# A change to a kernel

A Trainium2 kernel in raw Bass for eight cores. Each change is traced through the code before it is run; then its result is given, and at the end why.

## The inputs

The reference program's inputs, by name, type and shape, before any split over the cores:

~~~text
L0_attn_hidden_states: float32 [1, 1024, 256]
L0_attn_W_qkvz: float32 [256, 12288]
L0_attn_W_ba: float32 [256, 64]
L0_attn_conv_w: float32 [8192, 4]
L0_attn_dt_bias: float32 [32]
L0_attn_A_log: float32 [32]
L0_attn_norm_weight: float32 [128]
L0_attn_W_out: float32 [4096, 256]
L0_ffn_w_router: float32 [256, 16]
L0_ffn_we1: float32 [16, 256, 128]
L0_ffn_we3: float32 [16, 256, 128]
L0_ffn_we2: float32 [16, 128, 256]
L0_ffn_ws1: float32 [256, 512]
L0_ffn_ws3: float32 [256, 512]
L0_ffn_ws2: float32 [512, 256]
L0_c: float32 [1, 256]
L0_wmod: float32 [256, 1536]
~~~

## The kernel

This version passes the check below. Parts that the changes do not touch are left out, as marked.

~~~python
import numpy as np
import concourse.bass as bass
from concourse import mybir
from contextlib import ExitStack
F32 = mybir.dt.float32
F32R = mybir.dt.float32r
ALU = mybir.AluOpType
ACT = mybir.ActivationFunctionType
AX = mybir.AxisListType
CORES = 8
T, D = 1024, 256
C = 128
NC = T // C
OWN = NC - 1
KT = D // 128
NP = 16
# ... lines 17 to 19 left out
TAPS = 4
# ... lines 21 to 23 left out
HB = 64
BB = 16
QB = 2 * BB
NB = C // BB
UG = 8
NU = 2 * NC
SLOTS = 100
PE_SLOTS = {
# ... lines 32 to 38 stand in the diff
}
# ... lines 40 to 64 stand in the diff
FIRST = ("gate_rows", "decays_turned", "products_turned", "exps", "decay", "gates", "residual_gates", "softplus", "beta",
         "products", "tables")
def order(slots):
    parts = [(n * SLOTS + at, n, i, name, j) for n in range(NP) for i, (name, ats) in enumerate(slots.items())
             if n == 0 or name not in FIRST for j, at in enumerate(ats)]
# ... lines 70 to 85 stand in the diff
    with ctx:
        def sb(name, shape, dtype=F32):
            return ctx.enter_context(nc.sbuf_tensor(name, shape, dtype))
        def sem(name):
            return ctx.enter_context(nc.semaphore(name))
        def counted(name, per):
            return Count(sem(name), per)
        cst = sb("cst", [128, C_N])
# ... lines 94 to 108 left out
        sq_k = sb("sq_k", [128, NC, C])
        lt = sb("lt", [128, NU, C])
        am = [sb(f"am{i}", [128, NU, C]) for i in range(2)]
# ... lines 112 to 117 left out
        xd = sb("xd", [128, NU, QB])
        xt = sb("xt", [128, NU, HB])
        xc = sb("xc", [128, NU, QB])
        yc = sb("yc", [128, NU, HB])
        xf = sb("xf", [128, NU, C])
# ... lines 123 to 131 left out
        nk = [sb(f"nk{i}", [128, 5, NC]) for i in range(3)]
        sj = sb("sj", [128, 2, NC])
# ... lines 134 to 139 left out
        shift = sb("shift", [128, KT, NC])
# ... lines 141 to 146 left out
        A_RING, I_RING, KSB, GRB, OB = bank[0:2], bank[2:5], bank[5], bank[6], bank[7]
        ident = cst[:, C_ID:C_ID + 128]
        ones = cst[:, C_ONE:C_ONE + 1]
        def bc(ap, shape):
            return ap.broadcast_to(shape)
        flags = {}
        def flag(name):
            if name not in flags:
                flags[name] = sem(name)
            return flags[name]
        steps = {}
        def link(eng, name, ins):
            steps[name] = steps.get(name, 0) + 1
            ins.then_inc(flag(name), 1)
            eng.wait_ge(flag(name), steps[name])
# ... lines 162 to 165 left out
        split = counted("weights_split", 1)
        hi_ready = counted("weights_rounded", 1)
        full = {part: counted(f"{part}_filled", len(PE_SLOTS[part])) for part in A_PARTS + I_PARTS}
        k_copied, v0_copied, v1_copied = (counted(f"{w}_copied", 2) for w in ("keys", "first_values", "second_values"))
        qz_done = counted("query_and_gate_copied", 1)
# ... lines 171 to 173 left out
        k_conv, q_conv, v_conv = (counted("key_conv", 1), counted("query_conv", 1),
                                  [counted(f"value_conv{h}", 1) for h in range(2)])
        k_silu, q_silu = counted("key_silu", 1), counted("query_silu", 1)
        v_silu = [counted(f"value_silu{h}", 1) for h in range(2)]
        sqk_ready, sqq_ready = counted("key_squares", 1), counted("query_squares", 1)
        nk_ready, nq_ready = counted("key_norms", 1), counted("query_norm", 1)
        inv_norm = counted("inverse_norms_ready", 1)
        sj_ready = counted("key_factors_ready", 1)
# ... lines 182 to 199 stand in the diff
        gr_full, st_ready = counted("state_step_full", 2 * OWN), counted("state_ready", 2 * OWN)
        xr_full, u_ready, qs_full, pu_full, pu_copied = (counted(w, 1) for w in (
            "u_full", "u_ready", "query_state_full", "query_u_full", "query_u_copied"))
# ... lines 203 to 209 stand in the diff
        for parts, ring in ((A_PARTS, A_RING), (I_PARTS, I_RING)):
            fills = [fill for fill in order(PE_SLOTS) if fill[1] in parts]
            for i, fill in enumerate(fills):
# ... lines 213 to 269 left out
        block = ctx.enter_context(nc.Block())
        @block.sync
        def _(sp):
# ... lines 273 to 278 left out
            sp.dma_start(cst[:, :], consts).then_inc(flag("consts_loaded"), 16)
            sp.dma_start(vld[:, :], valid).then_inc(flag("valid_loaded"), 16)
            sp.dma_start(wba_sb, w_ba.rearrange("(k p) m -> p k m", p=128)).then_inc(flag("wba_loaded"), 16)
            sp.dma_start(dtb, bc(dt_bias.unsqueeze(0), [128, NH])).then_inc(flag("gates_loaded"), 16)
            sp.dma_start(alg, bc(a_log.unsqueeze(0), [128, NH])).then_inc(flag("gates_loaded"), 16)
            for i, slot in enumerate((2, 5)):
                sp.dma_start(wgate_sb[:, :, i * D:(i + 1) * D], wm_v[:, :, slot, :]).then_inc(flag("wgate_loaded"), 16)
            sp.dma_start(nw[:, :], norm_w.unsqueeze(1)).then_inc(flag("nw_loaded"), 16)
            def weights(n):
                par = n % 2
                split.need(sp, n - 2, 1)
                full["qz"].need(sp, n - 2, 1)
                sp.dma_start(wq[par][:, :, :], w_v[:, :, n * PW:(n + 1) * PW]).then_inc(w_in[par].sem, 16)
                k_conv.need(sp, n - 2, 1)
                q_conv.need(sp, n - 2, 1)
                v_conv[0].need(sp, n - 2, 1)
                v_conv[1].need(sp, n - 2, 1)
                sp.dma_start(cw[par][:, 0:1, :], cw_v[:, NP + n:NP + n + 1, :]).then_inc(cw_in[par].sem, 16)
# ... lines 297 to 303 stand in the diff
            def out_weights(n):
# ... lines 305 to 311 stand in the diff
                                 am[n % 2][BB * b:BB * (b + 1), :, BB * b:BB * (b + 1)]).then_inc(blocks_stored.sem, 16)
            def load_blocks(n):
                blocks_stored.need(sp, n, blocks_stored.per)
                base.need(sp, n - 2, base.per)
                sp.dma_start(nt[n % 2][:, :, :].rearrange("p i t -> p (i t)"),
                             d_blocks[n % 2].rearrange("u b i t -> (u b) (i t)")).then_inc(blocks_in.sem, 16)
            def store_inverses(n):
                base.need(sp, n, base.per)
                xd_in.need(sp, n - 2, xd_in.per)
                sp.dma_start(d_inverses[n % 2].rearrange("u b i t -> (u b) (i t)"),
# ... lines 322 to 329 stand in the diff
                    at = BB * (b % 2)
                    sp.dma_start(xd[BB * b:BB * (b + 1), :, at:at + BB],
                                 d_inverses[n % 2, :, b].rearrange("u i t -> i u t")).then_inc(xd_in.sem, 16)
# ... lines 333 to 340 left out
            sp.dma_start(lastb, bc(d_last.rearrange("h c -> (h c)").unsqueeze(0), [128, NH * NC])).then_inc(
# ... lines 342 to 351 left out
            ks_full.need(sp, NP - 2, 2 * OWN)
            sp.dma_start(x_own, x_v[:, OWN, :]).then_inc(flag("own_loaded"), 16)
            qz_done.need(sp, NP - 1, 1)
            q_conv.need(sp, NP - 1, 1)
# ... lines 356 to 362 stand in the diff
                sp.dma_start(e_w1[i], e1[:, i * QE:(i + 1) * QE]).then_inc(flag(f"w_loaded_experts{i // 2}"), 16)
            v_conv[1].need(sp, NP - 1, 1)
            v_silu[0].need(sp, NP - 1, 1)
            for i in range(2, 4):
                sp.dma_start(e_w3[i], e3[:, i * QE:(i + 1) * QE]).then_inc(flag("w_loaded_experts1"), 16)
            full["vt"].need(sp, NP - 1, 4)
            k_silu.need(sp, NP - 1, 1)
# ... lines 370 to 383 left out
        PE = nc.tensor
        @block.tensor
        def _(pe):
            pe.wait_ge(flag("wmod_loaded"), 64)
            pe.wait_ge(flag("silu_c"), 1)
            for j in range(4):
                for h in range(2):
                    for k in range(KT):
                        at = j * D + 128 * h
# ... lines 393 to 412 left out
            def fill(n, part, j=0):
                held = before[n, part, j]
                if held is not None:
                    read = drained[held[1]]
                    read.need(pe, held[0], (held[2] + 1) * read.per // full[held[1]].per)
                return bank_of(n, part, j)
            def project(b, col, q):
                parts = [(w, h, k) for w, h in ((w_hi, h_hi), (w_hi, h_lo), (w_lo, h_hi)) for k in range(KT)]
                for i, (w, h, k) in enumerate(parts):
# ... lines 422 to 436 stand in the diff
                    pe.wait_ge(flag("silu_c_spread"), 1)
                    pe.wait_ge(flag("wgate_loaded"), 32)
                    for j in range(2):
                        for k in range(KT):
                            last = PE.matmul(GATEB[:, D * j:D * (j + 1)], scb[:, k, :],
                                             wgate_sb[:, k, j * D:(j + 1) * D], start=(k == 0), stop=(k == KT - 1))
                    last.then_inc(flag("gate_rows"), 1)
# ... lines 444 to 457 left out
                elif name in ("k", "v0", "v1"):
                    b = fill(n, name, j)
                    split.need(pe, n, 1)
                    if n == 0:
                        pe.wait_ge(flag("h_split"), 2)
                    project(b, {"k": KCOL, "v0": VCOL, "v1": VCOL + 128}[name], j).then_inc(full[name].sem, 1)
                elif name == "nk":
# ... lines 465 to 471 stand in the diff
                    k_silu.need(pe, n, 1)
                    for i in range(4):
                        c = 4 * j + i
                        last = PE.matmul(b[:, C * i:C * (i + 1)], keys[:, c, :], keys[:, c, :], start=True, stop=True)
                    last.then_inc(full["kk"].sem, 1)
                elif name == "qz":
# ... lines 478 to 485 left out
                    last.then_inc(full["qz"].sem, 1)
                elif name == "kq":
# ... lines 488 to 491 left out
                    PE.matmul(b[:, C:C + 1], sq_q[:, :], ones, start=True, stop=True).then_inc(full["kq"].sem, 1)
                elif name == "vt":
# ... lines 494 to 496 left out
                    for i in range(4):
                        c, h = 2 * j + i // 2, i % 2
                        last = PE.transpose(b[:, C * i:C * (i + 1)], vT[:, h, C * c:C * (c + 1)], ident)
                    last.then_inc(full["vt"].sem, 1)
                elif name == "y0":
# ... lines 502 to 511 stand in the diff
                        last = PE.transpose(b[:, C * i:C * (i + 1)], keys[:, 4 * j + i, :], ident)
# ... lines 513 to 536 stand in the diff
                                         start=True, stop=True)
                    last.then_inc(full["z"].sem, 1)
                elif name == "t":
                    b = fill(n, name, j)
# ... lines 541 to 551 stand in the diff
                    b = fill(n, name, j)
                    km_done.need(pe, n, 4)
                    t_done.need(pe, n, j // 2 + 1)
                    for i in range(4):
                        u = 4 * j + i
                        last = PE.matmul(b[:, C * i:C * (i + 1)], xf[:, u, :], km[:, u, :], start=True, stop=True)
                    last.then_inc(full["g"].sem, 1)
                elif name == "xo":
# ... lines 560 to 563 left out
                    last.then_inc(full["xo"].sem, 1)
# ... lines 565 to 578 left out
                elif name == "ks":
# ... lines 580 to 582 left out
                    for h in range(2):
                        st_ready.need(pe, n, 2 * (c - 1) + h + 1)
                        PE.matmul(KSB[:, C * h:C * (h + 1)], keys[:, c, :], st[:, h, :], start=True, stop=True).then_inc(
# ... lines 586 to 643 left out
            def down(t):
# ... lines 645 to 647 left out
                PE.matmul(bank[6 + t % 2][:, 0:D], gT[:, t % 4, :], expert(t)[2], start=True, stop=True).then_inc(
# ... lines 649 to 655 left out
        def _(act):
            A = nc.scalar.activation
            act.wait_ge(flag("c_loaded"), 16)
            A(scT, cT, ACT.Silu).then_inc(flag("silu_c"), 1)
            act.wait_ge(flag("mods_stored"), 1)
            for c in range(NC):
                act.wait_ge(flag("rows_turned0"), KT * (c // 4) + 1)
                A(hT[:, 0, C * c:C * (c + 1)], bank[c // 4][:, C * (c % 4):C * (c % 4 + 1)], ACT.Identity,
                  bias=shift[:, 0, c:c + 1], scale=modc[:, 2:3]).then_inc(flag("hT_ready0"), 1)
            act.wait_ge(flag("hT_ready0"), NC)
            A(h_hi[:, 0, :], hT[:, 0, :], ACT.Copy).then_inc(flag("h_rounded"), 1)
            act.wait_ge(flag("hT_ready1"), NC)
# ... lines 668 to 675 stand in the diff
            def part(n, name, j):
                if name == "exps":
                    act.wait_ge(flag("neg_abs_ready"), 1)
                    A(tmp[2], tmp[1], ACT.Exp).then_inc(flag("exp_ready"), 1)
                    act.wait_ge(flag("gates_loaded"), 32)
                    A(tmp[6][:, 0:NH], alg, ACT.Exp).then_inc(flag("exp_ready"), 1)
                    act.wait_ge(flag("b_copied"), 1)
                    A(tmp[7], tmp[5], ACT.Exp, scale=-1.0).then_inc(flag("exp_ready"), 1)
                elif name == "decay":
                    act.wait_ge(flag("g_ready"), 1)
                    A(tmp[3], tmp[4], ACT.Exp, scale=-1.0).then_inc(flag("alpha_ready"), 1)
                elif name == "round":
# ... lines 688 to 691 left out
                    A(w_hi[:, :, :], wq[n % 2][:, :, KCOL:ZCOL], ACT.Copy).then_inc(hi_ready.sem, 1)
                elif name in ("k", "v0", "v1"):
# ... lines 694 to 702 left out
                    A(xpad[t][:, 3 + 512 * j:3 + 512 * (j + 1)], b, ACT.Copy)
                    A(cacc[t][:, 512 * j:512 * (j + 1)], b, ACT.Copy,
                      scale=cw[n % 2][:, tap, TAPS - 1:TAPS]).then_inc(copied.sem, 1)
                elif name == "k_silu":
                    ks_full.need(act, n - 3, 2 * OWN)
                    k_conv.need(act, n, 1)
                    A(kT[n % 3][:, :, :].rearrange("p a b -> p (a b)"), cacc[0][:, :], ACT.Silu).then_inc(k_silu.sem, 1)
                elif name == "k_square":
# ... lines 711 to 727 stand in the diff
                    q_silu.need(act, n - 1, 1)
                    A(xq[:, :], b[:, 0:QT], ACT.Copy)
                    A(cq[:, :], b[:, TAPS - 1:QT], ACT.Copy, scale=cw[n % 2][:, 1, TAPS - 1:TAPS])
                    o2_ready.need(act, n - 3, 1)
                    A(sz[n % 3][:, :, :].rearrange("p a b -> p (a b)"), b[:, 256:512], ACT.Silu).then_inc(qz_done.sem, 1)
                elif name == "q_silu":
                    qs_full.need(act, n - 3, 1)
                    q_conv.need(act, n, 1)
                    A(qT[n % 3][:, :], cq[:, :], ACT.Silu).then_inc(q_silu.sem, 1)
                elif name == "q_square":
                    q_silu.need(act, n, 1)
                    full["kq"].need(act, n - 1, 1)
                    A(sq_q[:, :], qT[n % 3][:, :], ACT.Square).then_inc(sqq_ready.sem, 1)
                elif name in ("v0_silu", "v1_silu"):
# ... lines 742 to 744 left out
                    A(vT[:, h, :], cacc[1 + h][:, :], ACT.Silu).then_inc(v_silu[h].sem, 1)
                elif name == "vt":
# ... lines 747 to 751 left out
                    for i in range(2):
                        c = 2 * j + i
                        last = A(vp[n % 2][:, c, :, :].rearrange("p a b -> p (a b)"), b[:, 256 * i:256 * (i + 1)], ACT.Copy,
                                 scale=nk[n % 3][:, 3, c:c + 1])
                    last.then_inc(vp_done.sem, 1)
                elif name == "kt":
# ... lines 758 to 760 left out
                    full["g"].need(act, n - 1, 4)
                    q, h = j // 2, j % 2
                    b = filled(n, name, q)
                    for i in range(4):
                        c = 4 * q + i
# ... lines 766 to 795 stand in the diff
                    A(gk[n % 2][:, 4 * j:4 * j + 4, :].rearrange("p a b -> p (a b)"), b[:, :], ACT.Copy).then_inc(g_done.sem, 1)
                elif name == "xo":
                    xr_full.need(act, n - 1, 1)
                    b = filled(n, name)
                    A(xo[:, :, :].rearrange("p a b -> p (a b)"), b[:, 0:2 * C], ACT.Copy).then_inc(xo_done.sem, 1)
                elif name == "u":
# ... lines 802 to 805 left out
                    A(uu[:, :, :].rearrange("p a b -> p (a b)"), OB[:, 0:256], ACT.Copy).then_inc(u_ready.sem, 1)
                elif name == "o1":
                    pu_full.need(act, n, 1)
                    o2_ready.need(act, n - 1, 1)
                    A(o1[:, :, :].rearrange("p a b -> p (a b)"), OB[:, 0:256], ACT.Copy).then_inc(pu_copied.sem, 1)
# ... lines 811 to 823 left out
                elif name == "ogt":
# ... lines 825 to 827 left out
                    A(ogt[:, :, :].rearrange("p a b -> p (a b)"), OB[:, 0:256], ACT.Copy, scale=nw[:, :]).then_inc(
# ... lines 829 to 832 left out
            for k in range(KT):
                A(h2[:, k, :], bank[0][:, 128 * k:128 * (k + 1)], ACT.Identity, bias=modc[:, 4 + k:5 + k],
                  scale=modc[:, 6 + k:7 + k]).then_inc(flag("h2_ready"), 1)
            act.wait_ge(flag("logits_shifted"), 1)
            A(pv[:, 0:NE], lg, ACT.Exp).then_inc(flag("exp_logits"), 1)
# ... lines 838 to 842 left out
        V = nc.vector
        @block.vector
        def _(dve):
# ... lines 846 to 907 left out
            def group(g):
                return slice(UG * g, UG * (g + 1))
            def filled(n, name, j=0):
                full[name].need(dve, n, j + 1)
                return bank_of(n, name, j)
            def part(n, name, j):
                norms, taps = nk[n % 3], cw[n % 2]
# ... lines 915 to 932 left out
                elif name == "softplus":
# ... lines 934 to 944 left out
                    else:
# ... lines 946 to 948 left out
                        V.tensor_tensor(gg.rearrange("p (c h) -> p c h", c=NC), aa.rearrange("p (c h) -> p c h", c=NC),
                                        bc(tmp[6][:, 0:NH].unsqueeze(1), [128, NC, NH]), ALU.mult).then_inc(flag("g_ready"), 1)
# ... lines 951 to 968 left out
                elif name == "tables":
# ... lines 970 to 974 left out
                    V.tensor_copy(table(1), lastb.rearrange("p (g r c) -> p g r c", g=NP, r=2)).then_inc(
# ... lines 976 to 978 left out
                elif name == "k_conv":
# ... lines 980 to 983 left out
                    V.scalar_tensor_tensor(out=cacc[0][:, :], in0=xpad[0][:, j:j + T], scalar=taps[:, 0, j:j + 1],
                                           in1=cacc[0][:, :], op0=ALU.mult, op1=ALU.add).then_inc(
                                               (k_tap if j < TAPS - 2 else k_conv).sem, 1)
                elif name == "nk":
                    if j == 0:
# ... lines 989 to 1001 stand in the diff
                            dve.wait_ge(flag("beta_stored"), 1)
                        V.tensor_tensor(sj[:, :, :], tab[:, n, 2, :, :], bc(norms[:, 2:3, :], [128, 2, NC]),
                                        ALU.mult).then_inc(sj_ready.sem, 1)
                elif name == "decays":
                    decay_products(n, j)
                elif name == "wl":
                    sj_ready.need(dve, n, 1)
                    lt_ready.need(dve, n, 4)
# ... lines 1010 to 1015 stand in the diff
                    cw_in[n % 2].need(dve, n // 2, 48)
                    if j:
                        v_tap[h].need(dve, n, j)
                    V.scalar_tensor_tensor(out=cacc[1 + h][:, :], in0=xpad[1 + h][:, j:j + T],
                                           scalar=taps[:, 2 + h, j:j + 1], in1=cacc[1 + h][:, :], op0=ALU.mult,
                                           op1=ALU.add).then_inc((v_tap[h] if j < TAPS - 2 else v_conv[h]).sem, 1)
                elif name == "q_conv":
                    qz_done.need(dve, n, 1)
# ... lines 1024 to 1026 left out
                    V.scalar_tensor_tensor(out=cq[:, :], in0=xq[:, j:j + C], scalar=taps[:, 1, j:j + 1], in1=cq[:, :],
                                           op0=ALU.mult, op1=ALU.add).then_inc((q_tap if j < TAPS - 2 else q_conv).sem, 1)
                elif name == "kq":
                    b = filled(n, name)
                    pu_full.need(dve, n - 3, 1)
                    V.tensor_scalar(norms[:, 1, 0:1], b[:, C:C + 1], 1e-6, float(C), ALU.add, ALU.mult).then_inc(
                        nq_ready.sem, 1)
                    for h in range(2):
                        last = V.scalar_tensor_tensor(out=amq[n % 3][:, h, :], in0=b[:, 0:C], scalar=sj[:, h, OWN:OWN + 1],
                                                      in1=lt[:, NC * h + OWN, :], op0=ALU.mult, op1=ALU.mult)
# ... lines 1037 to 1061 stand in the diff
                        vp_done.need(dve, n, 4)
                        xr_full.need(dve, n - 1, 1)
                    ks_full.need(dve, n, 2 * c)
                    for h in range(2):
                        V.scalar_tensor_tensor(out=rr[:, h, :], in0=KSB[:, C * h:C * (h + 1)],
                                               scalar=tab[:, n, 0, h, c:c + 1], in1=vp[n % 2][:, c, h, :],
                                               op0=ALU.mult, op1=ALU.add).then_inc(r_ready.sem, 1)
                elif name == "st":
                    c = j
                    gr_full.need(dve, n, 2 * c + 2)
                    for h in range(2):
                        add = GRB[:, C * h:C * (h + 1)]
# ... lines 1074 to 1094 left out
                elif name == "acc":
                    wo_full.need(dve, n, 1)
                    acc_done.need(dve, n - 1, 1)
                    V.tensor_tensor(acc[:, :], OB[:, 256:512], acc[:, :], ALU.add).then_inc(acc_done.sem, 1)
# ... lines 1099 to 1129 left out
            for t in range(NT + 2):
# ... lines 1131 to 1137 left out
                if t >= 2:
# ... lines 1139 to 1141 left out
                    V.scalar_tensor_tensor(out=acc2[:, :], in0=bank[6 + t % 2][:, 0:D], scalar=cwt[:, t - 2:t - 1],
                                           in1=acc2[:, :], op0=ALU.mult, op1=ALU.add).then_inc(flag("down_added"), 1)
            dve.wait_ge(flag("down_added"), NT)
            then(V.tensor_tensor(acc2[:, :], acc2[:, :], gate[:, 1, :], ALU.mult))
            V.tensor_tensor(acc2[:, :], acc2[:, :], acc[:, :], ALU.add).then_inc(flag("out_ready"), 1)
        @block.gpsimd
        def _(pool):
            P = nc.gpsimd
            pool.wait_ge(flag("pads_cleared"), 1)
            def rstds(part, count):
                pool.wait_ge(flag(f"variances{part}"), 1)
                link(pool, "pool_step", P.tensor_scalar(rstd[:, 0:count], mv[:, 0:count, 1], 1e-5, None, ALU.add))
                P.tensor_tensor(rstd[:, 0:count], rstd[:, 0:count], nhalf[:, 0:count], ALU.pow).then_inc(
                    flag(f"rstd{part}"), 1)
            rstds(0, NC)
            def part(n, name, j):
                norms = nk[n % 3]
                if name == "split":
# ... lines 1160 to 1171 stand in the diff
                    inverses_stored.need(pool, n - 2, 16)
                    P.tensor_scalar(inverse[:, :, :], block[:, :, :], -1.0, None, ALU.mult).then_inc(base.sem, 1)
                    base.need(pool, n, 1)
                    P.memset(inverse[:, :, :].rearrange("p c t -> p (c t)")[:, 0:BB * BB:BB + 1], 1.0).then_inc(base.sem, 1)
                    for i in range(1, BB - 1):
                        rest = [128, i, BB - 1 - i]
                        base.need(pool, n, 2 * i)
                        P.tensor_tensor(pg[:, 0:i, i + 1:BB], bc(inverse[:, 0:i, i:i + 1], rest),
                                        bc(block[:, i:i + 1, i + 1:BB], rest), ALU.mult).then_inc(base.sem, 1)
# ... lines 1181 to 1183 left out
                elif name == "roots":
                    nk_ready.need(pool, n, 1)
                    nq_ready.need(pool, n, 1)
                    P.tensor_tensor(norms[:, 3, :], norms[:, 0, :], half[:, 0, :], ALU.pow).then_inc(rs_ready.sem, 1)
                    P.tensor_tensor(norms[:, 4, 0:1], norms[:, 1, 0:1], half[:, 1, 0:1], ALU.pow).then_inc(rs_ready.sem, 1)
                elif name == "scale":
# ... lines 1190 to 1193 left out
                    P.tensor_scalar(t1, total, 1.0 / C, 1e-6, ALU.mult, ALU.add).then_inc(f_step.sem, 1)
                    f_step.need(pool, n, 1)
                    P.tensor_tensor(t2, t1, half[:, 1, 0:2], ALU.pow).then_inc(f_step.sem, 1)
                    f_step.need(pool, n, 2)
                    P.tensor_scalar(t3, t2, nk[n % 3][:, 4, 0:1], None, ALU.mult).then_inc(f_step.sem, 1)
# ... lines 1199 to 1238 left out
~~~

## The check

Each version is built for the chip and then run in the instruction-level simulator with its race detector on. The run must end, and the outputs must be finite and agree with the reference within bounds. A version can fail by a data race, a semaphore race, a deadlock, NaN or inf, wrong values, a read of memory that it has not written, or a refusal by the build. The simulator fills memory that was never written with NaN and refuses most reads of bytes that still belong to an earlier tile.

## Change 1, to the kernel above

~~~diff
--- before.py
+++ after.py
@@ -32,7 +32,7 @@
     "gate_rows": (0,), "decays_turned": (71,), "products_turned": (119,),
     "k": (43, 59), "v0": (69, 73), "nk": (93,), "kk": (100, 102),
     "v1": (122, 136), "qz": (141,), "kq": (146,), "vt": (177, 178, 183, 190),
-    "y0": (208, 217), "kt": (209, 234), "u0": (218, 224), "y1": (225, 239), "u1": (237, 242), "z": (245, 270),
+    "y0": (208,), "kt": (209, 234), "u0": (218,), "y1": (228,), "u1": (240,), "z": (245, 270),
     "t": (262, 276), "g": (274, 288, 289, 291), "xo": (292,),
     "gr": (301, 311, 323, 335, 340, 360, 372), "ks": (307, 320, 329, 338, 344, 368, 375), "qs": (379,), "ux": (382,),
     "pu": (387,), "ot": (410,), "wo": (421,),
@@ -40,25 +40,25 @@
 ACT_SLOTS = {
     "exps": (0,), "decay": (57,),
     "round": (36,), "k": (53, 56), "v0": (69, 82), "k_silu": (91,), "k_square": (92,),
-    "kk": (113, 114, 115, 116), "v1": (130, 137), "qz": (145,), "q_silu": (149,),
+    "v1": (130, 137), "qz": (145,), "q_silu": (149,),
     "v0_silu": (146,), "q_square": (150,),
     "v1_silu": (176,), "vt": (184, 186, 187, 194),
-    "kt": (218, 219, 234, 238), "xf": (232, 247), "y1": (235, 244), "p": (239, 254), "z": (255, 270), "t": (267, 288),
+    "kt": (218, 219, 234, 238), "xf": (232,), "y1": (235,), "p": (244,), "z": (255, 270), "t": (267, 288),
     "g": (283, 290, 295, 311), "xo": (312,),
     "u": (385,), "o1": (389,), "squares": (393,), "o3": (396,), "ogt": (417,),
 }
 DVE_SLOTS = {
     "gates": (0,), "residual_gates": (77,), "softplus": (33, 40, 60), "beta": (20,), "products": (83,),
     "tables": (107,),
-    "k_conv": (79, 80, 82), "nk": (95, 96, 97),
+    "k_conv": (79, 80, 82), "nk": (95, 96, 97), "kk": (106, 107, 112, 113),
     "decays": (89, 90, 92, 93), "wl": (111,), "v0_conv": (101, 104, 105), "v1_conv": (134, 137, 149),
-    "q_conv": (142, 145, 147), "kq": (152,), "turn": (191, 194),
-    "y0": (202, 206), "u0": (209, 212), "turn_again": (214, 216),
+    "q_conv": (142, 145, 147), "kq": (152,), "turn": (191,),
+    "y0": (210,), "u0": (220,), "turn_again": (222,),
     "st": (298, 303, 310, 322, 339, 361, 371), "r": (300, 308, 315, 331, 354, 365, 378), "o1": (387,), "o2": (388,),
     "acc": (413,),
 }
 POOL_SLOTS = {
-    "split": (86,), "triangle": (112, 113), "substitute": (140,), "roots": (187,), "scale": (390,),
+    "split": (86,), "substitute": (140,), "roots": (187,), "scale": (390,),
 }
 SP_SLOTS = {"weights": (-45,), "decays": (52,), "gather": (114,), "blocks_in": (116,), "out_weights": (121,),
             "blocks_out": (160,), "scatter": (162,)}
@@ -70,16 +70,19 @@
     return [(n, name, j) for _, n, _, name, j in sorted(parts)]
 A_PARTS, I_PARTS = ("k", "v0", "nk", "kk", "v1", "qz", "kq", "vt"), ("y0", "kt", "u0", "y1", "u1", "z", "t", "g", "xo")
 A_BANKS, I_BANKS = 2, 3
+NORM = 54
 C_ID = 0
 C_MASK = C_ID + 4 * 128
 C_ONE = C_MASK + QB
 C_N = C_ONE + 1
 class Count:
     def __init__(self, sem, per):
-        self.sem, self.per = sem, per
+        self.sem, self.per, self.passed = sem, per, {}
     def need(self, eng, n, k):
-        if n * self.per + k > 0:
-            eng.wait_ge(self.sem, n * self.per + k)
+        value = n * self.per + k
+        if value > self.passed.get(eng, 0):
+            eng.wait_ge(self.sem, value)
+            self.passed[eng] = value
 def adaln_block(nc, x, valid, w_qkvz, w_ba, conv_w, dt_bias, a_log, norm_w, w_out, w_router, we1, we3, we2,
                 ws1, ws3, ws2, c_in, wmod, consts, d_alpha, d_last, d_blocks, d_inverses, out):
     ctx = ExitStack()
@@ -182,18 +185,17 @@
         wl_ready = counted("key_scales_ready", 1)
         rs_ready = counted("roots_ready", 2)
         lt_ready = counted("decay_products_ready", 4)
-        kk_copied = counted("key_products_scaled", 4)
-        am_ready = counted("triangles_ready", 2)
+        am_ready = counted("triangles_ready", 4)
         amq_ready = counted("query_products_ready", 1)
         km_done = counted("keys_scaled", 4)
         vp_done = counted("values_scaled", 4)
         blocks_stored, blocks_in = counted("blocks_in_dram", 16 * NB), counted("blocks_loaded", 16)
         base = counted("substitution_steps", 2 * (BB - 1))
         inverses_stored, xd_in = counted("inverses_in_dram", 16), counted("inverses_placed", 16 * NB)
-        turned = counted("blocks_turned", 2)
-        yc_ready, xc_added, xt_turned, xf_copied = (counted(w, 2) for w in (
+        turned = counted("blocks_turned", 1)
+        yc_ready, xc_added, xt_turned, xf_copied = (counted(w, 1) for w in (
             "level0_product", "level0_added", "level0_turned", "level0_copied"))
-        y1_done, p_done = counted("level1_product", 2), counted("level1_added", 2)
+        y1_done, p_done = counted("level1_product", 1), counted("level1_added", 1)
         z_done, t_done, g_done, xo_done = (counted("last_product", 2), counted("last_added", 2), counted("g_copied", 4),
                                            counted("own_inverse_turned", 1))
         ks_full, r_ready = counted("key_state_full", 2 * OWN), counted("r_ready", 2 * OWN)
@@ -203,7 +205,7 @@
         o1_ready, o2_ready, o3_ready, og_full, ogt_ready, wo_full, acc_done = (counted(w, 1) for w in (
             "o1_ready", "o2_ready", "o3_ready", "o_turned", "o_turned_copied", "out_full", "out_added"))
         ss_ready, f_step = counted("square_sums", 2), counted("scale_steps", 3)
-        drained = {"k": k_copied, "v0": v0_copied, "nk": nk_ready, "kk": kk_copied, "v1": v1_copied, "qz": qz_done,
+        drained = {"k": k_copied, "v0": v0_copied, "nk": nk_ready, "kk": am_ready, "v1": v1_copied, "qz": qz_done,
                    "kq": amq_ready, "vt": vp_done, "y0": yc_ready, "kt": km_done, "u0": xc_added, "y1": y1_done,
                    "u1": p_done, "z": z_done, "t": t_done, "g": g_done, "xo": xo_done}
         banks, before = {}, {}
@@ -297,7 +299,7 @@
                 sp.dma_start(cw[par][:, 1:2, :], cw_v[:, n:n + 1, :]).then_inc(cw_in[par].sem, 16)
                 sp.dma_start(cw[par][:, 2:4, :], cw_v[:, 2 * (NP + n):2 * (NP + n) + 2, :]).then_inc(cw_in[par].sem, 16)
             def decays(n):
-                am_ready.need(sp, n - 1, 2)
+                am_ready.need(sp, n - 1, 4)
                 wl_ready.need(sp, n - 1, 1)
                 amq_ready.need(sp, n - 1, 1)
                 sp.dma_start(lt[:, :, :], bc(al_v[n:n + 1], [128, NU, C])).then_inc(al_in.sem, 16)
@@ -305,7 +307,7 @@
                 wo_full.need(sp, n - 3, 1)
                 sp.dma_start(wo[n % 3][:, :, :], wo_v[:, 2 * n:2 * n + 2, :]).then_inc(wo_in[n % 3].sem, 16)
             def gather(n):
-                am_ready.need(sp, n, 2)
+                am_ready.need(sp, n, 4)
                 blocks_in.need(sp, n - 2, 16)
                 for b in range(NB):
                     sp.dma_start(d_blocks[n % 2, :, b].rearrange("u i t -> i u t"),
@@ -322,8 +324,8 @@
                              xg[n % 2][:, :, :].rearrange("p i t -> p (i t)")).then_inc(inverses_stored.sem, 16)
             def scatter(n):
                 inverses_stored.need(sp, n, 16)
-                full["u0"].need(sp, n - 1, 2)
-                turned.need(sp, n - 1, 2)
+                full["u0"].need(sp, n - 1, 1)
+                turned.need(sp, n - 1, 1)
                 if n == 0:
                     sp.wait_ge(flag("pads_cleared"), 1)
                 for b in range(NB):
@@ -356,7 +358,7 @@
             sp.dma_start(wr_sb, w_router.rearrange("(k p) m -> p k m", p=128)).then_inc(flag("wr_loaded"), 16)
             k_conv.need(sp, NP - 1, 1)
             v_conv[0].need(sp, NP - 1, 1)
-            am_ready.need(sp, NP - 1, 2)
+            am_ready.need(sp, NP - 1, 4)
             wl_ready.need(sp, NP - 1, 1)
             amq_ready.need(sp, NP - 1, 1)
             for i in range(4):
@@ -422,15 +424,17 @@
                     last = PE.matmul(b[:, :], w[:, k, col - KCOL:col - KCOL + 128], h[:, k, 512 * q:512 * (q + 1)],
                                      start=(i == 0), stop=(i == len(parts) - 1))
                 return last
-            def blocks(b, at, g, lhs, rhs, rows=(0, QB, HB, HB + QB), shift=0):
-                for i in range(UG):
-                    u = UG * g + i
+            def blocks(b, lhs, rhs, rows=(0, QB, HB, HB + QB), shift=0):
+                for u in range(NU):
                     for p in rows:
-                        last = PE.matmul(b[p + shift:p + shift + QB, at + QB * i:at + QB * (i + 1)], lhs(u, p), rhs(u, p),
+                        last = PE.matmul(b[p + shift:p + shift + QB, QB * u:QB * (u + 1)], lhs(u, p), rhs(u, p),
                                          start=True, stop=True)
                 return last
             def block(t):
                 return lambda u, p: t[p:p + QB, u, 0:QB]
+            def turned_block(u, p):
+                at = QB if p == HB + QB else 0
+                return xt[p:p + QB, u, at:at + QB]
             def part(n, name, j):
                 keys, a = kT[n % 3], am[n % 2]
                 if name == "gate_rows":
@@ -465,7 +469,7 @@
                     b = fill(n, name)
                     sqk_ready.need(pe, n, 1)
                     for c in range(NC):
-                        last = PE.matmul(b[:, c:c + 1], sq_k[:, c, :], ones, start=True, stop=True)
+                        last = PE.matmul(b[:, NORM * c:NORM * c + C], sq_k[:, c, :], bc(ones, [128, C]), start=True, stop=True)
                     last.then_inc(full["nk"].sem, 1)
                 elif name == "kk":
                     b = fill(n, name, j)
@@ -502,10 +506,9 @@
                     if n == 0:
                         pe.wait_ge(flag("tables_ready"), 1)
                     b = fill(n, name, j)
-                    am_ready.need(pe, n, 2)
-                    turned.need(pe, n, j + 1)
-                    blocks(b, 0, j, lambda u, p: a[p:p + QB, u, p:p + QB], block(xc)).then_inc(
-                        full["y0"].sem, 1)
+                    am_ready.need(pe, n, 4)
+                    turned.need(pe, n, 1)
+                    blocks(b, lambda u, p: a[p:p + QB, u, p:p + QB], block(xc)).then_inc(full["y0"].sem, 1)
                 elif name == "kt":
                     b = fill(n, name, j)
                     for i in range(4):
@@ -513,24 +516,23 @@
                     last.then_inc(full["kt"].sem, 1)
                 elif name == "u0":
                     b = fill(n, name, j)
-                    yc_ready.need(pe, n, j + 1)
-                    blocks(b, 0, j, block(xd), block(yc)).then_inc(
-                        full["u0"].sem, 1)
+                    yc_ready.need(pe, n, 1)
+                    blocks(b, block(xd), block(yc)).then_inc(full["u0"].sem, 1)
                 elif name == "y1":
                     b = fill(n, name, j)
-                    xc_added.need(pe, n, j + 1)
-                    blocks(b, 0, j, lambda u, p: a[p:p + QB, u, p + QB:p + 2 * QB], block(xc), (0, HB), QB).then_inc(
+                    xc_added.need(pe, n, 1)
+                    blocks(b, lambda u, p: a[p:p + QB, u, p + QB:p + 2 * QB], block(xc), (0, HB), QB).then_inc(
                         full["y1"].sem, 1)
                 elif name == "u1":
                     b = fill(n, name, j)
-                    y1_done.need(pe, n, j + 1)
-                    xt_turned.need(pe, n, j + 1)
-                    blocks(b, 0, j, block(xt), block(yc), (QB, HB + QB))
-                    blocks(b, 256, j, block(yc), block(xt), (HB + QB,), -QB).then_inc(full["u1"].sem, 1)
+                    y1_done.need(pe, n, 1)
+                    xt_turned.need(pe, n, 1)
+                    blocks(b, turned_block, block(yc), (QB, HB + QB))
+                    blocks(b, block(yc), turned_block, (HB + QB,), -QB).then_inc(full["u1"].sem, 1)
                 elif name == "z":
                     b = fill(n, name, j)
-                    p_done.need(pe, n, j + 1)
-                    xf_copied.need(pe, n, j + 1)
+                    p_done.need(pe, n, 1)
+                    xf_copied.need(pe, n, 1)
                     for i in range(UG):
                         u = UG * j + i
                         last = PE.matmul(b[HB:C, HB * i:HB * (i + 1)], a[0:HB, u, HB:C], xf[0:HB, u, 0:HB],
@@ -541,11 +543,7 @@
                     z_done.need(pe, n, j + 1)
                     for i in range(UG):
                         u = UG * j + i
-                        PE.matmul(b[HB:HB + QB, HB * i:HB * (i + 1)], xt[HB:HB + QB, u, 0:QB], yc[HB:HB + QB, u, :],
-                                  start=True, stop=True)
-                    for i in range(UG):
-                        u = UG * j + i
-                        last = PE.matmul(b[HB + QB:C, HB * i:HB * (i + 1)], xt[HB:C, u, QB:HB], yc[HB:C, u, :],
+                        last = PE.matmul(b[HB:C, HB * i:HB * (i + 1)], xt[HB:C, u, :], yc[HB:C, u, :],
                                          start=True, stop=True)
                     last.then_inc(full["t"].sem, 1)
                 elif name == "g":
@@ -668,8 +666,8 @@
             A(h_own[:, :, :], hT[:, :, T - QT:T], ACT.Copy).then_inc(flag("h_split"), 1)
             def group(g):
                 return slice(UG * g, UG * (g + 1))
-            def units(b, at, p, size, w):
-                return b[p:p + size, at:at + UG * w].rearrange("p (u c) -> p u c", u=UG)
+            def units(b, p, size, w):
+                return b[p:p + size, :].rearrange("p (u c) -> p u c", c=w)
             def filled(n, name, j=0):
                 full[name].need(act, n, j + 1)
                 return bank_of(n, name, j)
@@ -711,17 +709,6 @@
                     k_silu.need(act, n, 1)
                     full["nk"].need(act, n - 1, 1)
                     A(sq_k[:, :, :], kT[n % 3][:, :, :], ACT.Square).then_inc(sqk_ready.sem, 1)
-                elif name == "kk":
-                    sj_ready.need(act, n, 1)
-                    if n == 1:
-                        act.wait_ge(flag("gate_rows"), 1)
-                    full["z"].need(act, n - 2, 2)
-                    q, h = j // 2, j % 2
-                    b = filled(n, name, q)
-                    for i in range(4):
-                        c = 4 * q + i
-                        last = A(am[n % 2][:, NC * h + c, :], b[:, C * i:C * (i + 1)], ACT.Copy, scale=sj[:, h, c:c + 1])
-                    last.then_inc(kk_copied.sem, 1)
                 elif name == "qz":
                     b = filled(n, name)
                     q_conv.need(act, n - 1, 1)
@@ -766,30 +753,29 @@
                         last = A(km[:, NC * h + c, :], b[:, C * i:C * (i + 1)], ACT.Copy, scale=wl[n % 2][:, h, c:c + 1])
                     last.then_inc(km_done.sem, 1)
                 elif name == "xf":
-                    xc_added.need(act, n, j + 1)
+                    xc_added.need(act, n, 1)
                     full["g"].need(act, n - 1, 4)
                     full["xo"].need(act, n - 1, 1)
                     for p in range(0, C, QB):
-                        last = A(xf[p:p + QB, group(j), p:p + QB], xc[p:p + QB, group(j), :], ACT.Copy)
+                        last = A(xf[p:p + QB, :, p:p + QB], xc[p:p + QB, :, :], ACT.Copy)
                     last.then_inc(xf_copied.sem, 1)
                 elif name == "y1":
-                    b = filled(n, name, j)
+                    b = filled(n, name)
                     for p in (QB, HB + QB):
-                        last = A(yc[p:p + QB, group(j), 0:QB], units(b, 0, p, QB, QB), ACT.Copy, scale=-1.0)
+                        last = A(yc[p:p + QB, :, 0:QB], units(b, p, QB, QB), ACT.Copy, scale=-1.0)
                     last.then_inc(y1_done.sem, 1)
                 elif name == "p":
-                    b = filled(n, "u1", j)
+                    b = filled(n, "u1")
                     for p in (QB, HB + QB):
-                        A(xf[p:p + QB, group(j), p - QB:p], units(b, 0, p, QB, QB), ACT.Copy)
-                    xt_turned.need(act, n, j + 1)
-                    A(xt[HB + QB:C, group(j), QB:HB], xt[HB + QB:C, group(j), 0:QB], ACT.Copy)
-                    A(xt[HB:HB + QB, group(j), QB:HB], units(b, 256, HB, QB, QB), ACT.Copy).then_inc(p_done.sem, 1)
+                        A(xf[p:p + QB, :, p - QB:p], units(b, p, QB, QB), ACT.Copy)
+                    xt_turned.need(act, n, 1)
+                    A(xt[HB:HB + QB, :, QB:HB], units(b, HB, QB, QB), ACT.Copy).then_inc(p_done.sem, 1)
                 elif name == "z":
                     b = filled(n, name, j)
-                    A(yc[HB:C, group(j), :], units(b, 0, HB, HB, HB), ACT.Copy, scale=-1.0).then_inc(z_done.sem, 1)
+                    A(yc[HB:C, group(j), :], units(b, HB, HB, HB), ACT.Copy, scale=-1.0).then_inc(z_done.sem, 1)
                 elif name == "t":
                     b = filled(n, name, j)
-                    A(xf[HB:C, group(j), 0:HB], units(b, 0, HB, HB, HB), ACT.Copy).then_inc(t_done.sem, 1)
+                    A(xf[HB:C, group(j), 0:HB], units(b, HB, HB, HB), ACT.Copy).then_inc(t_done.sem, 1)
                 elif name == "g":
                     gr_full.need(act, n - 2, 2 * OWN)
                     b = filled(n, name, j)
@@ -989,13 +975,13 @@
                         b = filled(n, name)
                         o3_ready.need(dve, n - 3, 1)
                         rs_ready.need(dve, n - 3, 1)
-                        V.tensor_scalar(norms[:, 0, :], b[:, 0:NC], 1e-6, None, ALU.add).then_inc(nk_ready.sem, 1)
+                        V.tensor_scalar(norms[:, 0, :], b[:, 0:NORM * NC:NORM], 1e-6, None, ALU.add).then_inc(nk_ready.sem, 1)
                     elif j == 1:
                         nk_ready.need(dve, n, 1)
                         V.reciprocal(norms[:, 2, :], norms[:, 0, :]).then_inc(inv_norm.sem, 1)
                     else:
                         inv_norm.need(dve, n, 1)
-                        kk_copied.need(dve, n - 1, 4)
+                        am_ready.need(dve, n - 1, 4)
                         wl_ready.need(dve, n - 1, 1)
                         amq_ready.need(dve, n - 1, 1)
                         if n == 0:
@@ -1010,6 +996,20 @@
                     km_done.need(dve, n - 2, 4)
                     V.tensor_tensor(wl[n % 2][:, :, :], sj[:, :, :], lt[:, :, C - 1].rearrange("p (h c) -> p h c", h=2),
                                     ALU.mult).then_inc(wl_ready.sem, 1)
+                elif name == "kk":
+                    sj_ready.need(dve, n, 1)
+                    lt_ready.need(dve, n, 4)
+                    if n == 1:
+                        dve.wait_ge(flag("gate_rows"), 1)
+                    full["z"].need(dve, n - 2, 2)
+                    q, h = j // 2, j % 2
+                    b = filled(n, name, q)
+                    for i in range(4):
+                        u = NC * h + 4 * q + i
+                        last = V.scalar_tensor_tensor(out=am[n % 2][:, u, :], in0=b[:, C * i:C * (i + 1)],
+                                                      scalar=sj[:, h, 4 * q + i:4 * q + i + 1], in1=lt[:, u, :],
+                                                      op0=ALU.mult, op1=ALU.mult)
+                    last.then_inc(am_ready.sem, 1)
                 elif name in ("v0_conv", "v1_conv"):
                     h = ("v0_conv", "v1_conv").index(name)
                     (v0_copied, v1_copied)[h].need(dve, n, 2)
@@ -1037,25 +1037,28 @@
                     last.then_inc(amq_ready.sem, 1)
                 elif name == "turn":
                     xd_in.need(dve, n, xd_in.per)
-                    xf_copied.need(dve, n - 1, j + 1)
-                    full["y1"].need(dve, n - 1, j + 1)
-                    V.transpose(xc[:, group(j), :], xd[:, group(j), :]).then_inc(turned.sem, 1)
+                    xf_copied.need(dve, n - 1, 1)
+                    full["y1"].need(dve, n - 1, 1)
+                    V.transpose(xc[:, :, :], xd[:, :, :]).then_inc(turned.sem, 1)
                 elif name == "y0":
                     if n == 0:
                         dve.wait_ge(flag("gates_stored"), 1)
-                    full["t"].need(dve, n - 1, j + 1)
-                    b = filled(n, name, j)
-                    V.tensor_tensor(yc[:, group(j), 0:QB], b[:, 0:UG * QB].rearrange("p (u c) -> p u c", u=UG),
-                                    bc(cst[:, C_MASK:C_MASK + QB].unsqueeze(1), [128, UG, QB]),
+                    full["t"].need(dve, n - 1, 2)
+                    b = filled(n, name)
+                    V.tensor_tensor(yc[:, :, 0:QB], b[:, :].rearrange("p (u c) -> p u c", u=NU),
+                                    bc(cst[:, C_MASK:C_MASK + QB].unsqueeze(1), [128, NU, QB]),
                                     ALU.mult).then_inc(yc_ready.sem, 1)
                 elif name == "u0":
-                    b = filled(n, name, j)
-                    V.tensor_tensor(xc[:, group(j), :], b[:, 0:UG * QB].rearrange("p (u c) -> p u c", u=UG),
-                                    xc[:, group(j), :], ALU.add).then_inc(xc_added.sem, 1)
+                    b = filled(n, name)
+                    V.tensor_tensor(xc[:, :, :], b[:, :].rearrange("p (u c) -> p u c", u=NU), xc[:, :, :],
+                                    ALU.add).then_inc(xc_added.sem, 1)
                 elif name == "turn_again":
-                    xc_added.need(dve, n, j + 1)
-                    full["t"].need(dve, n - 1, j + 1)
-                    V.transpose(xt[:, group(j), 0:QB], xc[:, group(j), :]).then_inc(xt_turned.sem, 1)
+                    full["t"].need(dve, n - 1, 2)
+                    if n == 0:
+                        V.memset(xt[HB + QB:C, :, 0:QB], 0.0)
+                    xc_added.need(dve, n, 1)
+                    V.transpose(xt[0:HB + QB, :, 0:QB], xc[0:HB + QB, :, :])
+                    V.transpose(xt[HB + QB:C, :, QB:HB], xc[HB + QB:C, :, :]).then_inc(xt_turned.sem, 1)
                 elif name == "r":
                     c = j + 1
                     if c == 1:
@@ -1160,12 +1163,6 @@
                     hi_ready.need(pool, n, 1)
                     P.tensor_tensor(w_lo[:, :, :], wq[n % 2][:, :, KCOL:ZCOL], w_hi[:, :, :], ALU.subtract).then_inc(
                         split.sem, 1)
-                elif name == "triangle":
-                    lt_ready.need(pool, n, 4)
-                    kk_copied.need(pool, n, 2 * j + 2)
-                    own = am[n % 2][:, :, :].rearrange("p (h c) i -> p h c i", h=2)[:, :, 4 * j:4 * j + 4, :]
-                    decay = lt[:, :, :].rearrange("p (h c) i -> p h c i", h=2)[:, :, 4 * j:4 * j + 4, :]
-                    P.tensor_tensor(own, own, decay, ALU.mult).then_inc(am_ready.sem, 1)
                 elif name == "substitute":
                     block, inverse = nt[n % 2], xg[n % 2]
                     blocks_in.need(pool, n, 16)
~~~

### Trace

**Step 1. The hunks, in order.**
- PE_SLOTS: `y0`, `u0`, `y1`, `u1` go from two parts to one, at 208, 218, 228, 240.
- ACT_SLOTS: `kk` goes; `xf`, `y1`, `p` become one part each (232, 235, 244).
- DVE_SLOTS: `kk` arrives at 106, 107, 112, 113; `turn` 191, `y0` 210, `u0` 220, `turn_again` 222 become one part each.
- POOL_SLOTS: `triangle` goes.
- `NORM = 54`; `Count.need` skips a wait that the same engine already passed.
- Counters: `kk_copied` goes, `am_ready` counts 4, level counters count 1. `drained["kk"]` and the SP waits follow.
- PE: `blocks` covers 16 units; `nk` writes 128 columns per chunk at pitch 54; `u1` uses `turned_block`; `t` becomes one K=64, M=64 product.
- ACT: `units` loses its offset; `p` loses a copy inside `xt`.
- DVE: `nk` reads at stride 54; `kk` writes `am` from PSUM, `sj`, `lt`; `turn_again` adds a memset and two transposes.
- Pool: the triangle product goes.

**Step 2. Norm columns.** Chunk c writes columns 54c to 54c+127. c=0 covers 0..127, c=3 covers 162..289, c=7 covers 378..505, inside 512. Does a later chunk spoil column 54c? Chunk c+1 starts at 54c+54, so only earlier chunks touch it. The Trainium skill's TensorE page states that matmuls start and complete in program order, so chunk c is the last writer. The read `0:432:54` yields 0, 54, ..., 378, eight values. It closes.

**Step 3. Cached waits.** `value > self.passed.get(eng, 0)` skips only a threshold already met by that engine on a rising count. Code is unrolled over `n`, so an earlier wait still stands.

**Step 4. `kk` on DVE.** `in0` is PSUM, `in1=lt[:, u, :]` and the scalar `sj` are SBUF: one PSUM tensor input, legal by the PSUM page. Indices for j=0: q=0, h=0, u=0..3; j=1: u=8..11; j=3: u=12..15. All 16 units are written, with four increments. The refill threshold is (0+1)*4//2 = 2 for the first bank, which is j=0 and j=1, its two readers. `full["z"].need(dve, n - 2, 2)` guards `am[n % 2]`, and the `gate_rows` wait moved along with the work. For n=0, `kk` part 0 at 106 precedes `tables` at 107, but it needs only `sj`, `lt` (DVE 97 and 93) and PE `kk` at 100. No cycle shows here.

**Step 5. `xt` and the wider `t`.** `xt[HB:C, u, :]` now includes rows 96..127, columns 0..31. Who writes those? `V.memset(xt[HB + QB:C, :, 0:QB], 0.0)` at n=0. The later transposes write rows 0..95 of columns 0..31 and rows 96..127 of columns 32..63; ACT `p` writes rows 64..95 of columns 32..63. The zero block survives every trip, and `xt_turned` orders it before PE. The extra terms are zero times written `yc`. In `u1`, outputs land on partitions 32..63 and 96..127, then 64..95: disjoint quadrants. The values agree with the old form.

**Step 6. Ring order.** Fills per trip are y0, kt, u0, y1, kt, u1, z, t, z, g, t, g, g, g, xo: 15, so each trip repeats banks 2, 3, 4. `y1` refills the bank of `y0` after `yc_ready`; `u1` that of `u0` after `xc_added`; z0 that of `y1` after `y1_done`. Each drain is produced earlier in its own chain, so the ring itself adds no cycle.

**Step 7. Engine orders across trips.** `order` sorts on `n * SLOTS + at`, then n. Do the moved DVE slots still fit between the state steps of the preceding trip? Take n=1 against n=0, in absolute slots.

DVE: `st(0)` parts at 298, 303, 310; `r(0)` parts at 300, 308, 315; `y0(1)` at 310; `u0(1)` at 320.
PE: `y0(1)` 308, `kt(1)` 309, `gr(0)` part 1 at 311, `u0(1)` at 318, `ks(0)` part 1 at 320, `gr(0)` part 2 at 323.

DVE meets `r(0)` part j=1 at 308. There c=2, and `ks_full.need(dve, n, 2 * c)` waits for 4. `ks_full` counts 14 over seven parts, two per part (`for h in range(2)`), so values 3 and 4 come from `ks` part 1, PE slot 320.

PE reaches `u0(1)` at 318, before 320, and executes `yc_ready.need(pe, n, 1)`: value 1*1+1 = 2. The second increment of `yc_ready` is DVE `y0(1)` at 310, behind `r(0)` at 308.

So DVE waits at 308 for PE 320; PE waits at 318 for DVE 310. Each awaited instruction stands behind the blocked wait on its own queue. The cached `need` does not skip either wait, because neither value was passed earlier: PE passed 1 on `yc_ready`, DVE passed 2 on `ks_full`.

**Step 8. Was this order safe before?** The old DVE slots were `y0` 202 and 206, that is 302 and 306 here, both before `r` at 308. PE `u0` at 318 then had its operand, and PE went on to `ks` at 320. The old second `u0` on PE, at 324, stood after both `ks` part 1 and `gr` part 2. The move to 210 is what closes the loop.

A second loop exists: `st(0)` part 2 at 310 ties with `y0(1)`, and the lower n sorts first. It waits for `gr_full` 6 from PE 323, also behind `u0(1)`.

**Step 9. Can another engine free it?** `yc_ready` is incremented only by the DVE `y0` part, and `ks_full` only by PE `ks`. ACT, Pool and SP increment neither. The loops that walk the slot tables are left out of the printed code; the printed `order` is the one that also fixes the bank ring for PE.

**Step 10. Remaining places.** DVE `turn` at 191 waits on items of the trip before at 128 to 132, which is earlier work. ACT `xf` at 232 needs DVE `u0` at 220. The 96-partition transpose starts at partition 0 and the 32-partition one at 96, both in whole 32-row blocks. The Trainium skill describes DVE transposition as 32×32 blocks, which these keep.

**Step 11. Weighing.** Arithmetic, operands and buffer reuse appear sound. The fault is the circular wait of step 7, which holds on every schedule because each engine's queue is in order, and it is met in the second trip. The forecast is a hang: DVE held at the `r` step of trip 0, PE held at `u0` of trip 1, with no output produced.

Verdict before the run: it deadlocks (chance of passing: 6 in 100).

### Result

The version deadlocked.

~~~text
DeadlockException: Deadlock detected!
simulate(): machine quiescent with 56 timeline(s) still parked — deadlock:
  core 0 I-10678: parked on SemWait { wait: SyncWait { sync_type: semaphore, id: 172, ant_name: Some("key_state_full"), wait_mode: sem_ge_imm, wait_value: Some(4), wait_reg: None }, receive_overhead_ns: 7 }
  core 0 I-12951: parked on SemWait { wait: SyncWait { sync_type: semaphore, id: 157, ant_name: Some("blocks_loaded"), wait_mode: sem_ge_imm, wait_value: Some(48), wait_reg: None }, receive_overhead_ns: 8 }
  core 0 I-1458: parked on SemWait { wait: SyncWait { sync_type: semaphore, id: 162, ant_name: Some("level0_product"), wait_mode: sem_ge_imm, wait_value: Some(2), wait_reg: None }, receive_overhead_ns: 29 }
[cut]
~~~

## Trying a fix

Step 7 found it: `key_state_full` 4 is DVE's `r(0)`, `level0_product` 2 is PE's `u0(1)`; the message is cut. Same slip: PE `y1(1)` at 328 awaits DVE `u0(1)` at 320, behind `r(0)` part 2 at 315, which awaits PE `ks` at 329. Both DVE slots must move earlier.

~~~diff
--- before.py
+++ after.py
@@ -54,5 +54,5 @@
     "decays": (89, 90, 92, 93), "wl": (111,), "v0_conv": (101, 104, 105), "v1_conv": (134, 137, 149),
     "q_conv": (142, 145, 147), "kq": (152,), "turn": (191,),
-    "y0": (210,), "u0": (220,), "turn_again": (222,),
+    "y0": (206,), "u0": (212,), "turn_again": (222,),
     "st": (298, 303, 310, 322, 339, 361, 371), "r": (300, 308, 315, 331, 354, 365, 378), "o1": (387,), "o2": (388,),
     "acc": (413,),
~~~

DVE `y0(1)` at 306 now precedes `r(0)` at 308; the waits before it need PE only up to 311, before `u0(1)` at 318. DVE `u0(1)` at 312 precedes `r(0)` at 315 and needs PE only up to 323, before `y1(1)` at 328. `turn_again` at 322 needs PE 335, before `u1` at 340. Both bank rings keep their order. The remaining risk is a hidden race or value error in the new `xt`, norm or `am` code. Chance of passing: 85 in 100.

The patched version passed the check.

The run confirms that the order now closes no loop; the patched version was not run on a chip. It cures the fault and adds no wait. It gives up only the two later DVE slots. The cause's "Both DVE slots must move earlier" is too strong: PE's `u0` and `y1` could move later instead, to 324 and 330 by the printed waits. The pass covers all hunks together, so none is proven alone.

## Why change 1 failed

The rule comes from the code's waits plus the Trainium skill's pages: VectorE's queue is strict FIFO, and matmuls start in program order, only LDWEIGHTS being pulled ahead. A wait therefore also holds the work behind it. Before the change, DVE `y0` stood at 302 and 306, ahead of `r` at 308, and `u0` at 309 and 312, ahead of `r` at 315. A chip would hang too.

The trace in hindsight. The forecast of a deadlock was right, and step 7 decided it.

Step 6 is false at "Each drain is produced earlier in its own chain". Trip 1's `y0`, `kt` and `u0` refill banks last held by trip 0's third `g`, fourth `g` and `xo`, and the first `t` refills the bank of the second `kt`.

Step 8's second loop, `st` at 310 waiting for 6 from 323, is real by the printed slots. The patched version lacks it, since `y0` stands at 306. The trace did not follow the `u0` loop at 320, 328 and 329. Steps 7 and 9 rest on engine loops that are left out; the two parked waits support them, and so does the pass after two slot numbers were changed.

To carry over. When slots in an unrolled, software-pipelined kernel are moved, add the trip offset and list every wait that now stands ahead of the moved work on the same engine, those of other trips included. For each such wait, check that its producer does not stand, directly or through another engine, behind a wait for the moved work.
